# PE transposes of gathered rows and batch sums split into two 64-row halves, with the vector copies out of PSUM laid out to match

A Trainium2 kernel in raw Bass, reviewed for correctness before it was run.

## The reference

~~~python
import numpy as np
import jax
import jax.numpy as jnp
def _softmax(x, axis=-1):
    return jax.nn.softmax(x, axis=axis)
def _gelu(x):
    return jax.nn.gelu(x, approximate=True)
def _silu(x):
    return jax.nn.silu(x)
def _sigmoid(x):
    return jax.nn.sigmoid(x)
def _layernorm(x, axis=-1, eps=1e-05):
    m = jnp.mean(x, axis=axis, keepdims=True)
    v = jnp.var(x, axis=axis, keepdims=True)
    return (x - m) / jnp.sqrt(v + eps)
def _scatter_add(tgt, idx, src, axis=0):
    return tgt.at[idx].add(src)
def _segment_sum(src, seg, n):
    return jax.ops.segment_sum(src, seg, n)
kernel_name = 'mk_dlrm_tower_d1_rec_r8_ef8a60'
def setup_inputs(seed: int=0):
    np.random.seed(seed)
    _w = jnp.asarray
    def _rec_inputs():
        import jax
        import jax.numpy as jnp
        _tk = jax.random.key(seed)
        dense_ctx = jax.random.normal(jax.random.fold_in(_tk, 190), (2048, 16), jnp.float32)
        ids = jnp.stack([jax.random.randint(jax.random.fold_in(_tk, 200 + f), (2048,), 0, v, jnp.int32) for f, v in enumerate([125000, 12500, 12500, 1250, 1250, 125000, 12500, 12500, 1000, 125000, 12500, 12500, 1000, 1000, 1250, 12500, 1000, 12500, 1250, 1000, 1000, 1250, 1000, 1250, 1000, 1250, 1000, 1000, 1000, 1250, 1250, 1000])], axis=1)
        tbl_0 = 0.05 * jax.random.normal(jax.random.fold_in(_tk, 500 + 0), (125000, 64), jnp.float32)
        tbl_1 = 0.05 * jax.random.normal(jax.random.fold_in(_tk, 500 + 1), (12500, 64), jnp.float32)
        tbl_2 = 0.05 * jax.random.normal(jax.random.fold_in(_tk, 500 + 2), (12500, 64), jnp.float32)
        tbl_3 = 0.05 * jax.random.normal(jax.random.fold_in(_tk, 500 + 3), (1250, 64), jnp.float32)
        tbl_4 = 0.05 * jax.random.normal(jax.random.fold_in(_tk, 500 + 4), (1250, 64), jnp.float32)
        tbl_5 = 0.05 * jax.random.normal(jax.random.fold_in(_tk, 500 + 5), (125000, 64), jnp.float32)
        tbl_6 = 0.05 * jax.random.normal(jax.random.fold_in(_tk, 500 + 6), (12500, 64), jnp.float32)
        tbl_7 = 0.05 * jax.random.normal(jax.random.fold_in(_tk, 500 + 7), (12500, 64), jnp.float32)
        tbl_8 = 0.05 * jax.random.normal(jax.random.fold_in(_tk, 500 + 8), (1000, 64), jnp.float32)
        tbl_9 = 0.05 * jax.random.normal(jax.random.fold_in(_tk, 500 + 9), (125000, 64), jnp.float32)
        tbl_10 = 0.05 * jax.random.normal(jax.random.fold_in(_tk, 500 + 10), (12500, 64), jnp.float32)
        tbl_11 = 0.05 * jax.random.normal(jax.random.fold_in(_tk, 500 + 11), (12500, 64), jnp.float32)
        tbl_12 = 0.05 * jax.random.normal(jax.random.fold_in(_tk, 500 + 12), (1000, 64), jnp.float32)
        tbl_13 = 0.05 * jax.random.normal(jax.random.fold_in(_tk, 500 + 13), (1000, 64), jnp.float32)
        tbl_14 = 0.05 * jax.random.normal(jax.random.fold_in(_tk, 500 + 14), (1250, 64), jnp.float32)
        tbl_15 = 0.05 * jax.random.normal(jax.random.fold_in(_tk, 500 + 15), (12500, 64), jnp.float32)
        tbl_16 = 0.05 * jax.random.normal(jax.random.fold_in(_tk, 500 + 16), (1000, 64), jnp.float32)
        tbl_17 = 0.05 * jax.random.normal(jax.random.fold_in(_tk, 500 + 17), (12500, 64), jnp.float32)
        tbl_18 = 0.05 * jax.random.normal(jax.random.fold_in(_tk, 500 + 18), (1250, 64), jnp.float32)
        tbl_19 = 0.05 * jax.random.normal(jax.random.fold_in(_tk, 500 + 19), (1000, 64), jnp.float32)
        tbl_20 = 0.05 * jax.random.normal(jax.random.fold_in(_tk, 500 + 20), (1000, 64), jnp.float32)
        tbl_21 = 0.05 * jax.random.normal(jax.random.fold_in(_tk, 500 + 21), (1250, 64), jnp.float32)
        tbl_22 = 0.05 * jax.random.normal(jax.random.fold_in(_tk, 500 + 22), (1000, 64), jnp.float32)
        tbl_23 = 0.05 * jax.random.normal(jax.random.fold_in(_tk, 500 + 23), (1250, 64), jnp.float32)
        tbl_24 = 0.05 * jax.random.normal(jax.random.fold_in(_tk, 500 + 24), (1000, 64), jnp.float32)
        tbl_25 = 0.05 * jax.random.normal(jax.random.fold_in(_tk, 500 + 25), (1250, 64), jnp.float32)
        tbl_26 = 0.05 * jax.random.normal(jax.random.fold_in(_tk, 500 + 26), (1000, 64), jnp.float32)
        tbl_27 = 0.05 * jax.random.normal(jax.random.fold_in(_tk, 500 + 27), (1000, 64), jnp.float32)
        tbl_28 = 0.05 * jax.random.normal(jax.random.fold_in(_tk, 500 + 28), (1000, 64), jnp.float32)
        tbl_29 = 0.05 * jax.random.normal(jax.random.fold_in(_tk, 500 + 29), (1250, 64), jnp.float32)
        tbl_30 = 0.05 * jax.random.normal(jax.random.fold_in(_tk, 500 + 30), (1250, 64), jnp.float32)
        tbl_31 = 0.05 * jax.random.normal(jax.random.fold_in(_tk, 500 + 31), (1000, 64), jnp.float32)
        _rk = jax.random.fold_in(_tk, 7)
        W_top1 = 0.0441942 * jax.random.normal(jax.random.fold_in(_tk, 801), (512, 512), jnp.float32)
        W_top2 = 0.0441942 * jax.random.normal(jax.random.fold_in(_tk, 802), (512, 256), jnp.float32)
        W_top3 = 0.0625 * jax.random.normal(jax.random.fold_in(_tk, 803), (256, 1), jnp.float32)
        b_top1 = jnp.zeros((512,), jnp.float32)
        b_top2 = jnp.zeros((256,), jnp.float32)
        return (dense_ctx, ids, tbl_0, tbl_1, tbl_2, tbl_3, tbl_4, tbl_5, tbl_6, tbl_7, tbl_8, tbl_9, tbl_10, tbl_11, tbl_12, tbl_13, tbl_14, tbl_15, tbl_16, tbl_17, tbl_18, tbl_19, tbl_20, tbl_21, tbl_22, tbl_23, tbl_24, tbl_25, tbl_26, tbl_27, tbl_28, tbl_29, tbl_30, tbl_31, W_top1, b_top1, W_top2, b_top2, W_top3)
    dense_ctx, ids, tbl_0, tbl_1, tbl_2, tbl_3, tbl_4, tbl_5, tbl_6, tbl_7, tbl_8, tbl_9, tbl_10, tbl_11, tbl_12, tbl_13, tbl_14, tbl_15, tbl_16, tbl_17, tbl_18, tbl_19, tbl_20, tbl_21, tbl_22, tbl_23, tbl_24, tbl_25, tbl_26, tbl_27, tbl_28, tbl_29, tbl_30, tbl_31, W_top1, b_top1, W_top2, b_top2, W_top3 = _rec_inputs()
    def _L0_rec_setup():
        import jax, jax.numpy as jnp
        import numpy as np
        B, F, E = (512, 32, 64)
        P = F * (F - 1) // 2
        key = jax.random.key(seed)
        k1, k2 = jax.random.split(key)
        x = jax.random.normal(k1, (B, F, E), dtype=jnp.float32)
        kernel = jax.random.normal(k2, (E, P, E), dtype=jnp.float32) * 0.05
        return {'x': x, 'kernel': kernel}
    _L0_rec_all = _L0_rec_setup()
    _L0_rec_in = {k: v for k, v in _L0_rec_all.items() if k in ('kernel',)}
    del _L0_rec_all
    return {'dense_ctx': dense_ctx, 'ids': ids, 'tbl_0': tbl_0, 'tbl_1': tbl_1, 'tbl_2': tbl_2, 'tbl_3': tbl_3, 'tbl_4': tbl_4, 'tbl_5': tbl_5, 'tbl_6': tbl_6, 'tbl_7': tbl_7, 'tbl_8': tbl_8, 'tbl_9': tbl_9, 'tbl_10': tbl_10, 'tbl_11': tbl_11, 'tbl_12': tbl_12, 'tbl_13': tbl_13, 'tbl_14': tbl_14, 'tbl_15': tbl_15, 'tbl_16': tbl_16, 'tbl_17': tbl_17, 'tbl_18': tbl_18, 'tbl_19': tbl_19, 'tbl_20': tbl_20, 'tbl_21': tbl_21, 'tbl_22': tbl_22, 'tbl_23': tbl_23, 'tbl_24': tbl_24, 'tbl_25': tbl_25, 'tbl_26': tbl_26, 'tbl_27': tbl_27, 'tbl_28': tbl_28, 'tbl_29': tbl_29, 'tbl_30': tbl_30, 'tbl_31': tbl_31, 'W_top1': W_top1, 'b_top1': b_top1, 'W_top2': W_top2, 'b_top2': b_top2, 'W_top3': W_top3, 'L0_rec_kernel': _L0_rec_in['kernel']}
def reference(dense_ctx, ids, tbl_0, tbl_1, tbl_2, tbl_3, tbl_4, tbl_5, tbl_6, tbl_7, tbl_8, tbl_9, tbl_10, tbl_11, tbl_12, tbl_13, tbl_14, tbl_15, tbl_16, tbl_17, tbl_18, tbl_19, tbl_20, tbl_21, tbl_22, tbl_23, tbl_24, tbl_25, tbl_26, tbl_27, tbl_28, tbl_29, tbl_30, tbl_31, W_top1, b_top1, W_top2, b_top2, W_top3, L0_rec_kernel):
    import jax
    import jax.numpy as jnp
    def _L0_rec_ref(x, kernel):
        import jax, jax.numpy as jnp
        import numpy as np
        B, F, E = (512, 32, 64)
        P = F * (F - 1) // 2
        nf = x.shape[1]
        row_idx, col_idx = np.triu_indices(nf, k=1)
        p = x[:, row_idx, :]
        q = x[:, col_idx, :]
        kp = jnp.einsum('bpe,fpe,bpf->bp', p, kernel, q)
        return kp
    e = jnp.stack([tbl_0[ids[:, 0]], tbl_1[ids[:, 1]], tbl_2[ids[:, 2]], tbl_3[ids[:, 3]], tbl_4[ids[:, 4]], tbl_5[ids[:, 5]], tbl_6[ids[:, 6]], tbl_7[ids[:, 7]], tbl_8[ids[:, 8]], tbl_9[ids[:, 9]], tbl_10[ids[:, 10]], tbl_11[ids[:, 11]], tbl_12[ids[:, 12]], tbl_13[ids[:, 13]], tbl_14[ids[:, 14]], tbl_15[ids[:, 15]], tbl_16[ids[:, 16]], tbl_17[ids[:, 17]], tbl_18[ids[:, 18]], tbl_19[ids[:, 19]], tbl_20[ids[:, 20]], tbl_21[ids[:, 21]], tbl_22[ids[:, 22]], tbl_23[ids[:, 23]], tbl_24[ids[:, 24]], tbl_25[ids[:, 25]], tbl_26[ids[:, 26]], tbl_27[ids[:, 27]], tbl_28[ids[:, 28]], tbl_29[ids[:, 29]], tbl_30[ids[:, 30]], tbl_31[ids[:, 31]]], axis=1)
    z = _L0_rec_ref(e, L0_rec_kernel)
    z = z.reshape(z.shape[0], -1)
    h = jnp.concatenate([z, dense_ctx], axis=1)
    h = jnp.maximum(h @ W_top1 + b_top1, 0.0)
    h = jnp.maximum(h @ W_top2 + b_top2, 0.0)
    y = h @ W_top3
    return y
_drawn_inputs = setup_inputs
def setup_inputs(seed=0):
    import zlib
    import numpy as np
    out = dict(_drawn_inputs(seed))
    spreads = {'b_top1': (0.0, 0.1), 'b_top2': (0.0, 0.1)}
    factors = {'tbl_0': 6.413,
     'tbl_1': 5.931,
     'tbl_2': 5.79,
     'tbl_3': 5.841,
     'tbl_4': 4.74,
     'tbl_5': 6.029,
     'tbl_6': 5.631,
     'tbl_7': 5.011,
     'tbl_8': 5.646,
     'tbl_9': 5.807,
     'tbl_10': 5.564,
     'tbl_11': 5.427,
     'tbl_12': 5.258,
     'tbl_13': 5.173,
     'tbl_14': 5.735,
     'tbl_15': 5.652,
     'tbl_16': 5.334,
     'tbl_17': 5.952,
     'tbl_18': 5.013,
     'tbl_19': 5.405,
     'tbl_20': 5.226,
     'tbl_21': 5.622,
     'tbl_22': 5.976,
     'tbl_23': 5.897,
     'tbl_24': 5.938,
     'tbl_25': 5.478,
     'tbl_26': 5.614,
     'tbl_27': 5.534,
     'tbl_28': 5.855,
     'tbl_29': 5.589,
     'tbl_30': 5.66,
     'tbl_31': 6.04}
    for name, (base, spread) in spreads.items():
        noise = np.random.default_rng([zlib.crc32(name.encode()), seed]).standard_normal(out[name].shape)
        drawn = base * np.exp(spread * noise) if base else spread * noise
        out[name] = jnp.asarray(drawn.astype(out[name].dtype))
    for name, factor in factors.items():
        out[name] = (out[name] * factor).astype(out[name].dtype)
    return out
~~~

## The kernel before

This version passed the check below.

~~~python
import itertools
from contextlib import ExitStack
import concourse.bass as bass
from concourse import mybir
F32 = mybir.dt.float32
I32 = mybir.dt.int32
ALU = mybir.AluOpType
ACT = mybir.ActivationFunctionType
B, F, E = 2048, 32, 64
DENSE, H1, H2 = 16, 512, 256
P = 128
N = 512
TILES = N // P
CHUNKS = B // N
SEGMENTS = ((0, 0, 2), (0, 2, 4), (1, 0, 4), (2, 0, 4), (3, 0, 4))
PAIRS = F // 2
KEPT = 4
ROW_RING = 4
XT_RING = 22
Y_RING = 3
PRODUCT_RING = 4
BATCH_RING = 4
Z_RING = 4
SPECIALS = PAIRS // 4
BATCH_Q = tuple(range(KEPT, PAIRS))
MIXED = 4
SPECIAL_BEHIND = {5: 0, 8: 1, 12: 2}
GRAIN = 4
DVE_SHARE = (7, 4, 5, 6, 5)
BURSTS = (
    "05010 11020 22040 31010 01010 30010 42010 40010 32040 40020 34040 40010 61000 24040 32040 42030",
    "30020 43030 40020 42050 60000 30010 32000 42000 30000 50010 32351T 42440 41140 41001 51200 40000",
    "31002 40240 42130 40130 42241 41130 41130 40130 40020 40130 40140 42010 42010 42010 40040 42000T",
    "40140 42130 40130 41140 42330 41130 41230 40240 40110 40130 41100 40130 41130 40141 42001 42340",
    "41001 40230 42130 40140T 41230 41230 40130 42131 41340 41330 40130 40020 40132 40140 40230 40130",
    "40100 50200 30000T",
)
def chunk(g):
    return SEGMENTS[g][0]
def tiles(g):
    return range(SEGMENTS[g][1], SEGMENTS[g][2])
def half(g):
    return len(tiles(g)) < TILES
def columns(g):
    return slice(SEGMENTS[g][1] * P, SEGMENTS[g][2] * P)
def first_of(c):
    return min(g for g in range(len(SEGMENTS)) if chunk(g) == c)
def last_of(c):
    return max(g for g in range(len(SEGMENTS)) if chunk(g) == c)
def stored_duos():
    duos = []
    for q in range(1, PAIRS):
        duos += [("block", s, q) for s in range(q)]
        if q % 4 == 3:
            duos.append(("special", q // 4, None))
    return duos
def duo_order():
    duos = []
    for q in range(1, PAIRS):
        own = [("block", s, q) for s in range(q) if s >= KEPT or q not in BATCH_Q]
        if 1 < q < KEPT:
            own[0:2] = own[1], own[0]
        if q in SPECIAL_BEHIND:
            own.append(("special", SPECIAL_BEHIND[q], None))
        elif q == PAIRS - 1:
            own.insert(4, ("special", SPECIALS - 1, None))
        duos += own
    return duos
STORED = stored_duos()
PLACE = {duo: d for d, duo in enumerate(STORED)}
DUO = duo_order()
DUOS = len(DUO)
QUADS = DUOS // 2
Z_QUADS = P // 8
Z_BANKS = -(-QUADS // Z_QUADS)
LAST_ROWS = 2 * (QUADS - (Z_BANKS - 1) * Z_QUADS)
PIECES = [(0, 4)] + [(d, d + 8) for d in range(4, len(STORED), 8)]
LAYERS = ([(1, n, kb) for n in range(4) for kb in range(4)] + [(2, n, kb) for n in range(2) for kb in range(4)]
          + [(3, 0, kb) for kb in range(2)])
GROUPS = 7
BANK_ENDS = [min(QUADS, Z_QUADS * (kb + 1)) - 1 for kb in range(Z_BANKS)]
def top_pair(duo):
    return duo[2] if duo[0] == "block" else 4 * duo[1] + 3
def units_of(g, quad):
    pair = (2 * quad, 2 * quad + 1)
    if half(g) and all(DUO[a][0] == "block" for a in pair):
        return [("quad", g, quad)]
    return [("duo", g, a) for a in pair]
def unit_duos(unit):
    return (unit[2],) if unit[0] == "duo" else (2 * unit[2], 2 * unit[2] + 1)
def burst_order(bursts):
    units = [unit for g in range(len(SEGMENTS)) for quad in range(QUADS) for unit in units_of(g, quad)]
    pairs = [(g, q) for g in range(len(SEGMENTS)) for q in range(PAIRS)]
    steps, layers, batches, quads, towers = [], [], [], [], 0
    def take(queue, count):
        assert count <= len(queue)
        taken = queue[:count]
        del queue[:count]
        return taken
    for burst in bursts:
        duos, turns, before, fill, behind = map(int, burst[:5])
        for unit in take(units, duos):
            steps.append(unit)
            if unit[0] == "quad" or unit[2] % 2:
                quads.append((unit[1], unit_duos(unit)[-1] // 2))
        steps += take(layers, before)
        turned = take(pairs, turns)
        batches += [("batch", g, q, t) for g, q in turned if q in BATCH_Q for t in tiles(g)]
        while turned:
            g, q = turned[0]
            count = 2 if turned[1:2] == [(g, q + 1)] and (chunk(g) * PAIRS + q + 1) % XT_RING else 1
            steps.append(("turn", g, tuple(q for _, q in take(turned, count))))
        if burst[5:]:
            steps.append(("turn_batch", towers))
            towers += 1
        steps += take(batches, fill)
        steps += take(layers, behind)
        for g, quad in take(quads, len(quads)):
            if quad == (Z_BANKS - 1) * Z_QUADS:
                steps.append(("mix", g))
            steps.append(("sum", g, quad))
            if quad == QUADS - 1 and g == last_of(chunk(g)) and chunk(g) < CHUNKS - 1:
                layers += [("layer", chunk(g)) + piece for piece in LAYERS]
    assert not (units or pairs or batches or layers or quads) and towers == CHUNKS
    return steps
ORDER = burst_order(" ".join(BURSTS).split())
UNIT = [step for step in ORDER if step[0] in ("duo", "quad", "batch", "turn", "turn_batch")]
UNIT_OF = {step: g for g, step in enumerate(UNIT)}
TURN_OF = {(unit[1], q): g for g, unit in enumerate(UNIT) if unit[0] == "turn" for q in unit[2]}
DUO_UNIT = {(unit[1], a): unit for unit in UNIT if unit[0] in ("duo", "quad") for a in unit_duos(unit)}
PRODUCT = [unit for unit in UNIT if unit[0] in ("duo", "quad")]
PRODUCT_OF = {unit: n for n, unit in enumerate(PRODUCT)}
SUM_OF = {step[1:]: n for n, step in enumerate(step for step in ORDER if step[0] == "sum")}
BATCH = [unit for unit in UNIT if unit[0] == "batch"]
BATCH_OF = {unit: n for n, unit in enumerate(BATCH)}
DVE_SUMS = {unit for n, unit in enumerate(BATCH) if n % DVE_SHARE[unit[1]] == 1}
VECTOR_SUMS = list(itertools.accumulate(unit in DVE_SUMS for unit in BATCH))
def field_pair(duo, bank, half):
    kind, s, q = duo
    if kind == "block":
        return 2 * q + bank, 2 * s + half
    a, b, c, d = range(4 * s, 4 * s + 4)
    if bank:
        return (2 * b + 1, 2 * b) if half else (2 * a + 1, 2 * a)
    return (2 * c, 2 * c + 1) if half else (2 * d, 2 * d + 1)
def z_rows():
    def batch_pairs(q):
        return [(i, 2 * q + bank) for bank in range(2) for i in range(2 * KEPT)]
    rows = []
    for kb in range(Z_BANKS):
        for r in range(P):
            column_tile, s, half = r // 32, r % 32 // 2, r % 2
            quad = kb * Z_QUADS + s
            if quad < QUADS:
                duo = DUO[2 * quad + column_tile // 2]
                rows.append(tuple(sorted(field_pair(duo, column_tile % 2, half))))
            else:
                mixed = batch_pairs(BATCH_Q[column_tile]) + [4 * column_tile + i for i in range(4)]
                rows.append(mixed[r % 32 - LAST_ROWS])
    for q in BATCH_Q[MIXED:]:
        rows += batch_pairs(q)
    return rows
def dlrm_tower(nc, ids, tables, pair_kernel, dense, w1, b1, w2, b2, w3, out):
    with ExitStack() as ctx:
        def psum(name, shape):
            return ctx.enter_context(nc.psum_tensor(name, shape, F32))
        def sem(name):
            return ctx.enter_context(nc.semaphore(name))
        def sb(name, shape, dt=F32):
            return ctx.enter_context(nc.sbuf_tensor(name, shape, dt))
        kernel_sb = sb("kernel_sb", [P, len(STORED), 2 * E])
        xt = sb("xt", [P, XT_RING, N])
        special = sb("special", [P, 2, N])
        kept_rows = sb("kept_rows", [P, 2, TILES, 2 * KEPT, E])
        rows = sb("rows", [P, ROW_RING, TILES, 2, E])
        products = sb("products", [P, PRODUCT_RING, 2, N])
        batch_products = sb("batch_products", [P, BATCH_RING, 2, 2 * KEPT, E])
        z_batch = sb("z_batch", [P, TILES, 2, P])
        z_turned = sb("z_turned", [P, N])
        z_sb = sb("z_sb", [P, Z_RING, N])
        w1_sb = sb("w1_sb", [P, 4, H1])
        w2_sb = sb("w2_sb", [P, 4, H2])
        w3_sb = sb("w3_sb", [P, 2, 32])
        b1_sb = sb("b1_sb", [P, 4])
        b2_sb = sb("b2_sb", [P, 2])
        h1_sb = sb("h1_sb", [P, 4, N])
        h2_sb = sb("h2_sb", [P, 2, N])
        idx = sb("idx", [P, B // P, F], I32)
        identity = sb("identity", [P, P])
        selector = sb("selector", [P, 62])
        y_ps = [psum(f"y_ps{i}", [P, 2, N]) for i in range(Y_RING)]
        sum_ps = psum("sum_ps", [P, N])
        layer_ps = psum("layer_ps", [P, N])
        ids_landed = [sem(f"ids_landed{i}") for i in range(2)]
        kept_landed = [[sem(f"kept_landed{lane}_{q}") for q in range(KEPT)] for lane in range(2)]
        rows_landed = [[sem(f"rows_landed{lane}_{i}") for i in range(ROW_RING)] for lane in range(2)]
        identity_cleared = sem("identity_cleared")
        identity_made = sem("identity_made")
        selector_cleared = sem("selector_cleared")
        selector_made = sem("selector_made")
        z_cleared = sem("z_cleared")
        kernel_landed = [sem(f"kernel_landed{i}") for i in range(len(PIECES))]
        weights_landed = sem("weights_landed")
        dense_landed = sem("dense_landed")
        special_landed = sem("special_landed")
        unit_ready = sem("unit_ready")
        unit_done = sem("unit_done")
        quad_summed = sem("quad_summed")
        batch_summed = {"vector": sem("batch_summed_dve"), "scalar": sem("batch_summed_act")}
        mixed = sem("mixed")
        bank_kept = sem("bank_kept")
        layer_ready = sem("layer_ready")
        layer_kept = sem("layer_kept")
        out_written = sem("out_written")
        def slot_of(g, q):
            return (chunk(g) * PAIRS + q) % XT_RING
        def x_of(g, q):
            return xt[:, slot_of(g, q), columns(g)]
        def rows_of(g, q, t):
            if q < KEPT:
                return kept_rows[:, chunk(g) % 2, t, 2 * q:2 * q + 2]
            return rows[:, (q - KEPT) % ROW_RING, t]
        def lane(g):
            return int(SEGMENTS[g][1] > 0)
        def landed(g, q):
            return kept_landed[lane(g)][q] if q < KEPT else rows_landed[lane(g)][(q - KEPT) % ROW_RING]
        def landings(g, q):
            uses, own = (1, 1) if q < KEPT else ((PAIRS - KEPT) // ROW_RING, (q - KEPT) // ROW_RING + 1)
            before = sum(len(tiles(i)) for i in range(g) if lane(i) == lane(g))
            return 2 * 16 * (uses * before + own * len(tiles(g)))
        def z_of(c, kb):
            return z_sb[:, (c * Z_BANKS + kb) % Z_RING] if kb < Z_BANKS else z_turned[:]
        def batch_sums(unit):
            n = BATCH_Q.index(unit[2])
            if n < MIXED:
                return z_batch[:, unit[3], 0, 32 * n + LAST_ROWS:32 * n + LAST_ROWS + 16]
            return z_batch[:, unit[3], 1, 16 * (n - MIXED):16 * (n - MIXED) + 16]
        def half_place(a):
            return int(DUO[a][1] > DUO[a ^ 1][1])
        def product_of(g, a):
            unit = DUO_UNIT[g, a]
            first = half_place(a) * (N // 2) if unit[0] == "quad" else 0
            return PRODUCT_OF[unit] % PRODUCT_RING, slice(first, first + len(tiles(g)) * P)
        def batch_owner(unit):
            return "vector" if unit in DVE_SUMS else "scalar"
        def batches_summed(owner, upto):
            by_vector = VECTOR_SUMS[upto]
            return by_vector if owner == "vector" else upto + 1 - by_vector
        def last_batch(g, blocks):
            return max(n for n, unit in enumerate(BATCH) if unit[1] == g and unit[2] in blocks)
        def tower_bank(c, layer, n):
            if c < CHUNKS - 1 or layer == 3:
                return layer_ps[:]
            return y_ps[n // 2][:, n % 2] if layer == 1 else y_ps[2][:, n]
        def out_row(c):
            return 32 * (c % 4)
        def group(c, layer, n):
            return c * GROUPS + {1: n, 2: 4 + n, 3: 6}[layer]
        block = ctx.enter_context(nc.Block())
        @block.gpsimd
        def _(pool):
            nc.gpsimd.memset(identity[:], 0.0).then_inc(identity_cleared, 1)
            pool.wait_ge(identity_cleared, 1)
            nc.gpsimd.affine_select(out=identity[:], in_=identity[:], compare_op=ALU.not_equal, fill=1.0, base=0,
                                    pattern=[[-1, P]], channel_multiplier=1).then_inc(identity_made, 1)
            for g in range(len(SEGMENTS)):
                c, before = chunk(g), first_of(chunk(g)) - 1
                if g == 0:
                    pool.wait_ge(ids_landed[0], 16)
                elif g == first_of(1):
                    pool.wait_ge(ids_landed[1], 16)
                for q in range(PAIRS):
                    if q < KEPT and c >= 2:
                        pool.wait_ge(unit_done, max(UNIT_OF[unit] for unit in BATCH if chunk(unit[1]) == c - 2) + 1)
                    elif q >= KEPT + ROW_RING:
                        pool.wait_ge(unit_ready, TURN_OF[g, q - ROW_RING] + 1)
                    elif q >= KEPT and c:
                        pool.wait_ge(unit_ready, TURN_OF[before, q - ROW_RING + PAIRS - KEPT] + 1)
                    for h in range(2):
                        j = 2 * q + h
                        for t in tiles(g):
                            n = c * TILES + t
                            pool.indirect_dma_start(rows_of(g, q, t)[:, h, :], None, tables[j],
                                                    bass.IndirectOffsetOnAxis(ap=idx[:, n, j:j + 1], axis=0)
                                                    ).then_inc(landed(g, q), 16)
        @block.sync
        def _(sp):
            sp.dma_start(idx[:, 0:TILES], ids[:, 0:TILES]).then_inc(ids_landed[0], 16)
            for p, (lo, hi) in enumerate(PIECES):
                sp.dma_start(kernel_sb[:, lo:hi, :], pair_kernel[:, lo:hi, :]).then_inc(kernel_landed[p], 16)
                if p == 3:
                    sp.dma_start(idx[:, TILES:], ids[:, TILES:]).then_inc(ids_landed[1], 16)
            for dst, src in ((w1_sb, w1), (w2_sb, w2), (w3_sb, w3), (b1_sb, b1), (b2_sb, b2)):
                sp.dma_start(dst[:], src).then_inc(weights_landed, 16)
            def place_dense(c):
                first = c * TILES
                for m in range(4):
                    sp.dma_start(z_batch[:, :, 0, 32 * m + 32 - 4:32 * m + 32],
                                 dense[:, first:first + TILES, 4 * m:4 * m + 4]).then_inc(dense_landed, 16)
            def place_special(g, u):
                n = g * SPECIALS + u
                if n:
                    before = DUO_UNIT[(n - 1) // SPECIALS, DUO.index(("special", (n - 1) % SPECIALS, None))]
                    sp.wait_ge(unit_done, UNIT_OF[before] + 1)
                sp.wait_ge(unit_done, TURN_OF[g, 4 * u + 3] + 1)
                low, high, cols = slice(0, E), slice(E, P), columns(g)
                sp.dma_start(special[low, 1, cols], x_of(g, 4 * u)[low, :]).then_inc(special_landed, 16)
                sp.dma_start(special[high, 1, cols], x_of(g, 4 * u + 1)[low, :]).then_inc(special_landed, 16)
                sp.dma_start(special[high, 0, cols], x_of(g, 4 * u + 2)[high, :]).then_inc(special_landed, 16)
                sp.dma_start(special[low, 0, cols], x_of(g, 4 * u + 3)[high, :]).then_inc(special_landed, 16)
            def write_out(c):
                sp.wait_ge(layer_kept, group(c, 3, 0) + 1)
                row = out_row(c)
                sp.dma_start(out[:, c * N:c * N + N], z_turned[row:row + 1, :]).then_inc(out_written, 16)
            sp.wait_ge(z_cleared, 1)
            place_dense(0)
            for step in ORDER:
                if step[0] == "turn":
                    for q in step[2]:
                        if q % 4 == 3:
                            place_special(step[1], q // 4)
                elif step[0] == "mix" and step[1] == last_of(chunk(step[1])) and chunk(step[1]) < CHUNKS - 1:
                    sp.wait_ge(mixed, step[1] + 1)
                    place_dense(chunk(step[1]) + 1)
                elif step == ("layer", step[1]) + LAYERS[-1]:
                    write_out(step[1])
            write_out(CHUNKS - 1)
            sp.wait_ge(out_written, CHUNKS * 16)
        @block.tensor
        def _(pe):
            low, high = slice(0, E), slice(E, P)
            def turn(y, g, pairs):
                for n, q in enumerate(pairs):
                    pe.wait_ge(landed(g, q), landings(g, q))
                    for m, t in enumerate(tiles(g)):
                        last = nc.tensor.transpose(y[:, n, m * P:(m + 1) * P],
                                                   rows_of(g, q, t).rearrange("p h e -> p (h e)"), identity[:])
                last.then_inc(unit_ready, 1)
            def wait_for_batches(g, blocks):
                upto = last_batch(g, blocks)
                pe.wait_ge(batch_summed["scalar"], batches_summed("scalar", upto))
                if batches_summed("vector", upto):
                    pe.wait_ge(batch_summed["vector"], batches_summed("vector", upto))
            def turn_batch(y, c):
                for g in range(first_of(c), last_of(c) + 1):
                    wait_for_batches(g, BATCH_Q)
                for t in range(TILES):
                    last = nc.tensor.transpose(y[:, 0, t * P:(t + 1) * P], z_batch[:, t, 1, :], identity[:])
                last.then_inc(unit_ready, 1)
            def mix(g):
                pe.wait_ge(bank_kept, (g + 1) * Z_BANKS - 1)
                wait_for_batches(g, BATCH_Q[:MIXED])
                pe.wait_ge(dense_landed, (chunk(g) + 1) * 4 * 16)
                pe.wait_ge(z_cleared, 1)
                for t in tiles(g):
                    last = nc.tensor.matmul(sum_ps[:, t * P:(t + 1) * P], z_batch[:, t, 0, :], identity[:],
                                            start=(t == tiles(g)[0]), stop=False)
                last.then_inc(mixed, 1)
            def duo(y, g, a):
                kind, s, q = DUO[a]
                d, y = PLACE[DUO[a]], y[:, :, 0:len(tiles(g)) * P]
                if kind == "block":
                    nc.tensor.matmul(y[:, 0, :], kernel_sb[low, d, :], x_of(g, q)[low, :], start=True, stop=True)
                    last = nc.tensor.matmul(y[:, 1, :], kernel_sb[high, d, :], x_of(g, q)[high, :], start=True, stop=True)
                else:
                    nc.tensor.matmul(y[low, 0, :], kernel_sb[low, d, low], x_of(g, 4 * s + 3)[low, :], start=True, stop=True)
                    nc.tensor.matmul(y[low, 1, :], kernel_sb[high, d, low], x_of(g, 4 * s)[high, :], start=True, stop=True)
                    nc.tensor.matmul(y[high, 0, :], kernel_sb[low, d, high], x_of(g, 4 * s + 2)[low, :],
                                     start=True, stop=True)
                    last = nc.tensor.matmul(y[high, 1, :], kernel_sb[high, d, high], x_of(g, 4 * s + 1)[high, :],
                                            start=True, stop=True)
                last.then_inc(unit_ready, 1)
            def quad(y, g, number):
                for a in (2 * number, 2 * number + 1):
                    d, q, place = PLACE[DUO[a]], DUO[a][2], slice(half_place(a) * (N // 2), half_place(a) * (N // 2) + N // 2)
                    nc.tensor.matmul(y[:, 0, place], kernel_sb[low, d, :], x_of(g, q)[low, :], start=True, stop=True)
                    last = nc.tensor.matmul(y[:, 1, place], kernel_sb[high, d, :], x_of(g, q)[high, :], start=True, stop=True)
                last.then_inc(unit_ready, 1)
            def batch(y, g, q, t):
                d, samples = PLACE["block", 0, q], slice(t * P, t * P + P)
                x = xt[:, slot_of(g, q), samples]
                nc.tensor.matmul(y[:, 0, :], x[low, :],
                                 kernel_sb[low, d:d + KEPT, :].rearrange("p d f -> p (d f)"), start=True, stop=True)
                nc.tensor.matmul(y[:, 1, :], x[high, :],
                                 kernel_sb[high, d:d + KEPT, :].rearrange("p d f -> p (d f)"),
                                 start=True, stop=True).then_inc(unit_ready, 1)
            def add_up(g, quad):
                pe.wait_ge(unit_done, UNIT_OF[DUO_UNIT[g, 2 * quad + 1]] + 1)
                kb, s = quad // Z_QUADS, quad % Z_QUADS
                if s == 0 and g * Z_BANKS + kb >= 1:
                    pe.wait_ge(bank_kept, g * Z_BANKS + kb)
                last_bank = kb == Z_BANKS - 1
                for m in range(4):
                    slot, place = product_of(g, 2 * quad + m // 2)
                    last = nc.tensor.matmul(sum_ps[32 * m:32 * m + 32, columns(g)], selector[:, 30 - 2 * s:62 - 2 * s],
                                            products[:, slot, m % 2, place],
                                            start=(s == 0 and not last_bank), stop=(quad in BANK_ENDS))
                last.then_inc(quad_summed, 1)
            def layer(c, l, n, kb):
                if kb == 0 and group(c, l, n):
                    pe.wait_ge(layer_kept, group(c, l, n))
                if l == 1:
                    if n == 0 and kb == 0 and c == 0:
                        pe.wait_ge(weights_landed, 5 * 16)
                    if n == 0 and kb < Z_BANKS:
                        pe.wait_ge(bank_kept, last_of(c) * Z_BANKS + kb + 1)
                    elif n == 0:
                        pe.wait_ge(unit_done, UNIT_OF["turn_batch", c] + 1)
                    last = nc.tensor.matmul(layer_ps[:], w1_sb[:, kb, n * P:n * P + P], z_of(c, kb),
                                            start=(kb == 0), stop=(kb == 3))
                elif l == 2:
                    last = nc.tensor.matmul(layer_ps[:], w2_sb[:, kb, n * P:n * P + P], h1_sb[:, kb],
                                            start=(kb == 0), stop=(kb == 3))
                else:
                    last = nc.tensor.matmul(layer_ps[out_row(c):out_row(c) + 32], w3_sb[:, kb, :], h2_sb[:, kb],
                                            start=(kb == 0), stop=(kb == 1))
                if kb == 3 or l == 3 and kb == 1:
                    last.then_inc(layer_ready, 1)
            def last_tower(c):
                pe.wait_ge(unit_done, len(UNIT))
                pe.wait_ge(bank_kept, (last_of(c) + 1) * Z_BANKS - 1)
                early = [kb for kb in range(4) if kb != Z_BANKS - 1]
                for n in range(4):
                    for kb in early:
                        nc.tensor.matmul(tower_bank(c, 1, n), w1_sb[:, kb, n * P:n * P + P], z_of(c, kb),
                                         start=(kb == 0), stop=False)
                pe.wait_ge(bank_kept, (last_of(c) + 1) * Z_BANKS)
                for n in range(4):
                    nc.tensor.matmul(tower_bank(c, 1, n), w1_sb[:, Z_BANKS - 1, n * P:n * P + P], z_of(c, Z_BANKS - 1),
                                     start=False, stop=True).then_inc(layer_ready, 1)
                for kb in range(4):
                    pe.wait_ge(layer_kept, group(c, 1, kb) + 1)
                    for n in range(2):
                        last = nc.tensor.matmul(tower_bank(c, 2, n), w2_sb[:, kb, n * P:n * P + P], h1_sb[:, kb],
                                                start=(kb == 0), stop=(kb == 3))
                        if kb == 3:
                            last.then_inc(layer_ready, 1)
                for kb in range(2):
                    pe.wait_ge(layer_kept, group(c, 2, kb) + 1)
                    last = nc.tensor.matmul(layer_ps[out_row(c):out_row(c) + 32], w3_sb[:, kb, :], h2_sb[:, kb],
                                            start=(kb == 0), stop=(kb == 1))
                last.then_inc(layer_ready, 1)
            pe.wait_ge(identity_made, 1)
            pe.wait_ge(selector_made, 2)
            turned, pieces, g = 0, 0, 0
            for step in ORDER:
                kind = step[0]
                if kind == "sum":
                    add_up(step[1], step[2])
                    continue
                if kind == "mix":
                    mix(step[1])
                    continue
                if kind == "layer":
                    layer(*step[1:])
                    continue
                y = y_ps[g % Y_RING]
                if g >= Y_RING:
                    pe.wait_ge(unit_done, g - Y_RING + 1)
                if kind in ("duo", "quad", "batch"):
                    duos = [] if kind == "batch" else [DUO[a] for a in unit_duos(step)]
                    pairs = [step[2]] if kind == "batch" else [top_pair(of) for of in duos]
                    needed = max(TURN_OF[step[1], q] for q in pairs) + 1
                    if needed > turned:
                        turned = needed
                        pe.wait_ge(unit_done, turned)
                    place = max([PLACE[of] for of in duos] or [PLACE["block", KEPT - 1, step[2]]])
                    while pieces < len(PIECES) and PIECES[pieces][0] <= place:
                        pe.wait_ge(kernel_landed[pieces], 16)
                        pieces += 1
                if kind == "duo":
                    duo(y, *step[1:])
                elif kind == "quad":
                    quad(y, *step[1:])
                elif kind == "batch":
                    batch(y, *step[1:])
                elif kind == "turn":
                    turn(y, *step[1:])
                else:
                    turn_batch(y, step[1])
                g += 1
            last_tower(CHUNKS - 1)
        @block.scalar
        def _(act):
            def copy(dst, src):
                return nc.scalar.activation(dst, src, ACT.Copy)
            def copy_bank(g, kb):
                act.wait_ge(quad_summed, SUM_OF[g, BANK_ENDS[kb]] + 1)
                c = chunk(g)
                if c and kb == 1:
                    act.wait_ge(layer_ready, group(c - 1, 1, 3) + 1)
                copy(z_of(c, kb)[:, columns(g)], sum_ps[:, columns(g)]).then_inc(bank_kept, 1)
            def keep_layer(c, l, n):
                act.wait_ge(layer_ready, group(c, l, n) + 1)
                bank = tower_bank(c, l, n)
                if l == 1:
                    nc.scalar.activation(h1_sb[:, n], bank, ACT.Relu, bias=b1_sb[:, n:n + 1]).then_inc(layer_kept, 1)
                elif l == 2:
                    nc.scalar.activation(h2_sb[:, n], bank, ACT.Relu, bias=b2_sb[:, n:n + 1]).then_inc(layer_kept, 1)
                else:
                    row = out_row(c)
                    copy(z_turned[row:row + 32], bank[row:row + 32, :]).then_inc(layer_kept, 1)
            def sum_pair(unit, column):
                n = BATCH_OF[unit]
                if column == 0:
                    act.wait_ge(unit_done, UNIT_OF[unit] + 1)
                    if chunk(unit[1]) and unit[2:] == (BATCH_Q[0], 0):
                        act.wait_ge(mixed, unit[1])
                    if chunk(unit[1]) and unit[2:] == (BATCH_Q[MIXED], 0):
                        act.wait_ge(unit_ready, UNIT_OF["turn_batch", chunk(unit[1]) - 1] + 1)
                product = batch_products[:, n % BATCH_RING, column // 8, column % 8, :]
                last = nc.scalar.activation(product, product, ACT.Copy, accum_out=batch_sums(unit)[:, column:column + 1])
                if column == 15:
                    last.then_inc(batch_summed["scalar"], 1)
            act.wait_ge(weights_landed, 5 * 16)
            open_sums, g = [], 0
            for step in ORDER:
                kind = step[0]
                if kind == "sum" and step[2] in BANK_ENDS:
                    copy_bank(step[1], step[2] // Z_QUADS)
                elif kind == "layer" and (step[4] == 3 or step[2:] == LAYERS[-1]):
                    keep_layer(*step[1:4])
                if kind == "batch" and BATCH_OF[step] >= BATCH_RING:
                    due = [pair for pair in open_sums if BATCH_OF[pair[0]] <= BATCH_OF[step] - BATCH_RING]
                    for unit, column in due:
                        sum_pair(unit, column)
                    del open_sums[:len(due)]
                if kind == "batch" and step not in DVE_SUMS:
                    open_sums += [(step, column) for column in range(16)]
                ready = [pair for pair in open_sums if UNIT_OF[pair[0]] + 2 <= g][:GRAIN]
                for unit, column in ready:
                    sum_pair(unit, column)
                del open_sums[:len(ready)]
                if kind in ("duo", "quad", "batch", "turn", "turn_batch"):
                    g += 1
            for n in range(4):
                keep_layer(CHUNKS - 1, 1, n)
            for n in range(2):
                keep_layer(CHUNKS - 1, 2, n)
            keep_layer(CHUNKS - 1, 3, 0)
        @block.vector
        def _(dve):
            nc.vector.memset(selector[:], 0.0).then_inc(selector_cleared, 1)
            dve.wait_ge(selector_cleared, 1)
            nc.vector.memset(selector[0:E, 30:31], 1.0).then_inc(selector_made, 1)
            nc.vector.memset(selector[E:P, 31:32], 1.0).then_inc(selector_made, 1)
            nc.vector.memset(z_batch[:, :, 0, :], 0.0).then_inc(z_cleared, 1)
            def sum_batch(unit):
                dve.wait_ge(unit_done, UNIT_OF[unit] + 1)
                if chunk(unit[1]) and unit[2] < BATCH_Q[MIXED]:
                    dve.wait_ge(mixed, unit[1])
                nc.vector.tensor_reduce(batch_sums(unit),
                                        batch_products[:, BATCH_OF[unit] % BATCH_RING].rearrange("p b i e -> p (b i) e"),
                                        mybir.AxisListType.X, ALU.add).then_inc(batch_summed["vector"], 1)
            open_sums = []
            for step in ORDER:
                kind = step[0]
                if kind == "sum":
                    for unit in open_sums:
                        sum_batch(unit)
                    open_sums = []
                if kind in ("sum", "mix", "layer"):
                    continue
                g = UNIT_OF[step]
                y = y_ps[g % Y_RING]
                dve.wait_ge(unit_ready, g + 1)
                if kind in ("duo", "quad"):
                    n, duos = PRODUCT_OF[step], unit_duos(step)
                    if n >= PRODUCT_RING:
                        old = PRODUCT[n - PRODUCT_RING]
                        dve.wait_ge(quad_summed, SUM_OF[old[1], unit_duos(old)[0] // 2] + 1)
                    of, s, _ = DUO[duos[0]]
                    into, cols = products[:, n % PRODUCT_RING], columns(step[1])
                    size = len(tiles(step[1])) * P
                    if kind == "quad":
                        lower, upper = sorted(slot_of(step[1], DUO[a][1]) for a in duos)
                        by = xt[:, lower:upper + 1:upper - lower, cols].unsqueeze(1).to_broadcast([P, 2, 2, size])
                        nc.vector.tensor_tensor(into.rearrange("p b (d n) -> p b d n", d=2),
                                                y[:].rearrange("p b (d n) -> p b d n", d=2), by, ALU.mult).then_inc(unit_done, 1)
                    else:
                        if of == "block":
                            by = x_of(step[1], s).unsqueeze(1).to_broadcast([P, 2, size])
                        else:
                            dve.wait_ge(special_landed, 4 * 16 * (step[1] * SPECIALS + s + 1))
                            by = special[:, :, cols]
                        nc.vector.tensor_tensor(into[:, :, 0:size], y[:, :, 0:size], by, ALU.mult).then_inc(unit_done, 1)
                elif kind == "batch":
                    c, t = chunk(step[1]), step[3]
                    n = BATCH_OF[step]
                    if n >= BATCH_RING:
                        if BATCH[n - BATCH_RING] in open_sums:
                            sum_batch(open_sums.pop(0))
                        owner = batch_owner(BATCH[n - BATCH_RING])
                        dve.wait_ge(batch_summed[owner], batches_summed(owner, n - BATCH_RING))
                    by = kept_rows[:, c % 2, t].rearrange("p i e -> p (i e)").unsqueeze(1).to_broadcast([P, 2, N])
                    into = batch_products[:, n % BATCH_RING].rearrange("p b i e -> p b (i e)")
                    nc.vector.tensor_tensor(into, y[:], by, ALU.mult).then_inc(unit_done, 1)
                    if step in DVE_SUMS:
                        open_sums.append(step)
                elif kind == "turn":
                    pairs, size = step[2], len(tiles(step[1])) * P
                    slot = slot_of(step[1], pairs[0])
                    nc.vector.tensor_copy(xt[:, slot:slot + len(pairs), columns(step[1])],
                                          y[:, 0:len(pairs), 0:size]).then_inc(unit_done, 1)
                else:
                    if step[1]:
                        dve.wait_ge(out_written, step[1] * 16)
                    nc.vector.tensor_copy(z_turned[:], y[:, 0, :]).then_inc(unit_done, 1)
def kernel(**inputs):
    import numpy as np
    import concourse.bacc as bacc
    from concourse.bass_utils import run_bass_kernel_spmd
    pair_number = {}
    for i in range(F):
        for j in range(i + 1, F):
            pair_number[i, j] = len(pair_number)
    ids = np.ascontiguousarray(np.asarray(inputs["ids"]).reshape(B // P, P, F).transpose(1, 0, 2))
    by_pair = np.asarray(inputs["L0_rec_kernel"]).transpose(1, 0, 2)
    pair_kernel = np.empty((2, E, len(STORED), 2, E), np.float32)
    for d, duo in enumerate(STORED):
        for bank in range(2):
            for half in range(2):
                moving, by = field_pair(duo, bank, half)
                own = by_pair[pair_number[by, moving]] if by < moving else by_pair[pair_number[moving, by]].T
                pair_kernel[bank, :, d, half, :] = own
    pair_kernel = pair_kernel.reshape(P, len(STORED), 2 * E)
    pairs = len(pair_number)
    w1_rows = [pair_number[r] if isinstance(r, tuple) else pairs + r for r in z_rows()]
    w1 = np.ascontiguousarray(np.asarray(inputs["W_top1"])[w1_rows].reshape(4, P, H1).transpose(1, 0, 2))
    w2 = np.ascontiguousarray(np.asarray(inputs["W_top2"]).reshape(4, P, H2).transpose(1, 0, 2))
    w3 = np.ascontiguousarray(np.broadcast_to(np.asarray(inputs["W_top3"]).reshape(2, P).T[:, :, None], (P, 2, 32)))
    b1 = np.ascontiguousarray(np.asarray(inputs["b_top1"]).reshape(4, P).T)
    b2 = np.ascontiguousarray(np.asarray(inputs["b_top2"]).reshape(2, P).T)
    dense = np.ascontiguousarray(np.asarray(inputs["dense_ctx"]).reshape(B // P, P, DENSE).transpose(1, 0, 2))
    arrays = {"ids": ids, "pair_kernel": pair_kernel, "dense": dense, "w1": w1, "b1": b1, "w2": w2, "b2": b2, "w3": w3}
    for f in range(F):
        arrays[f"tbl_{f}"] = np.ascontiguousarray(inputs[f"tbl_{f}"])
    nc = bacc.Bacc("TRN2", target_bir_lowering=False, num_devices=1)
    ap = {n: nc.dram_tensor(n + "_dram", a.shape, mybir.dt.from_np(a.dtype), kind="ExternalInput").ap()
          for n, a in arrays.items()}
    out = nc.dram_tensor("out_dram", (1, B), F32, kind="ExternalOutput").ap()
    dlrm_tower(nc, ap["ids"], [ap[f"tbl_{f}"] for f in range(F)], ap["pair_kernel"], ap["dense"], ap["w1"], ap["b1"],
               ap["w2"], ap["b2"], ap["w3"], out)
    r = run_bass_kernel_spmd(nc, [{n + "_dram": a for n, a in arrays.items()}], core_ids=[0])
    return r.results[0]["out_dram"].reshape(B, 1)
~~~

## The change

Each 128x128 transpose becomes two transposes of 64 sample rows, one on the lower half of the PE array's rows and one on the upper half, so that the two can run side by side. The two halves of a concurrent couple write different banks of the unit's PSUM buffer. When two field pairs are turned together, the order crosses the banks and the old column layout is kept. A lone pair and the batch sums place lower halves in bank 0 and upper halves in bank 1, and the vector copy interleaves them on the way to SBUF.

~~~diff
--- before.py
+++ after.py
@@ -328,14 +328,23 @@
             sp.wait_ge(out_written, CHUNKS * 16)
         @block.tensor
         def _(pe):
             low, high = slice(0, E), slice(E, P)
+            def turn_half(into, rows_of_tile, part):
+                return nc.tensor.transpose(into, rows_of_tile[part, :], identity[part, part])
             def turn(y, g, pairs):
-                for n, q in enumerate(pairs):
+                for q in pairs:
                     pe.wait_ge(landed(g, q), landings(g, q))
-                    for m, t in enumerate(tiles(g)):
-                        last = nc.tensor.transpose(y[:, n, m * P:(m + 1) * P],
-                                                   rows_of(g, q, t).rearrange("p h e -> p (h e)"), identity[:])
+                for m, t in enumerate(tiles(g)):
+                    x = [rows_of(g, q, t).rearrange("p h e -> p (h e)") for q in pairs]
+                    if len(pairs) == 2:
+                        turn_half(y[:, 0, m * P:m * P + E], x[0], low)
+                        turn_half(y[:, 1, m * P + E:m * P + P], x[1], high)
+                        turn_half(y[:, 1, m * P:m * P + E], x[1], low)
+                        last = turn_half(y[:, 0, m * P + E:m * P + P], x[0], high)
+                    else:
+                        turn_half(y[:, 0, m * E:m * E + E], x[0], low)
+                        last = turn_half(y[:, 1, m * E:m * E + E], x[0], high)
                 last.then_inc(unit_ready, 1)
             def wait_for_batches(g, blocks):
                 upto = last_batch(g, blocks)
                 pe.wait_ge(batch_summed["scalar"], batches_summed("scalar", upto))
@@ -344,9 +353,10 @@
             def turn_batch(y, c):
                 for g in range(first_of(c), last_of(c) + 1):
                     wait_for_batches(g, BATCH_Q)
                 for t in range(TILES):
-                    last = nc.tensor.transpose(y[:, 0, t * P:(t + 1) * P], z_batch[:, t, 1, :], identity[:])
+                    turn_half(y[:, 0, t * E:t * E + E], z_batch[:, t, 1, :], low)
+                    last = turn_half(y[:, 1, t * E:t * E + E], z_batch[:, t, 1, :], high)
                 last.then_inc(unit_ready, 1)
             def mix(g):
                 pe.wait_ge(bank_kept, (g + 1) * Z_BANKS - 1)
                 wait_for_batches(g, BATCH_Q[:MIXED])
@@ -544,8 +554,10 @@
             dve.wait_ge(selector_cleared, 1)
             nc.vector.memset(selector[0:E, 30:31], 1.0).then_inc(selector_made, 1)
             nc.vector.memset(selector[E:P, 31:32], 1.0).then_inc(selector_made, 1)
             nc.vector.memset(z_batch[:, :, 0, :], 0.0).then_inc(z_cleared, 1)
+            def by_halves(columns_of_tiles):
+                return columns_of_tiles.rearrange("p (t b n) -> p b t n", b=2, n=E)
             def sum_batch(unit):
                 dve.wait_ge(unit_done, UNIT_OF[unit] + 1)
                 if chunk(unit[1]) and unit[2] < BATCH_Q[MIXED]:
                     dve.wait_ge(mixed, unit[1])
@@ -599,14 +611,19 @@
                         open_sums.append(step)
                 elif kind == "turn":
                     pairs, size = step[2], len(tiles(step[1])) * P
                     slot = slot_of(step[1], pairs[0])
-                    nc.vector.tensor_copy(xt[:, slot:slot + len(pairs), columns(step[1])],
-                                          y[:, 0:len(pairs), 0:size]).then_inc(unit_done, 1)
+                    if len(pairs) == 2:
+                        into, turned = xt[:, slot:slot + 2, columns(step[1])], y[:, :, 0:size]
+                    else:
+                        into, turned = by_halves(xt[:, slot, columns(step[1])]), y[:, :, 0:size // 2]
+                        turned = turned.rearrange("p b (t n) -> p b t n", n=E)
+                    nc.vector.tensor_copy(into, turned).then_inc(unit_done, 1)
                 else:
                     if step[1]:
                         dve.wait_ge(out_written, step[1] * 16)
-                    nc.vector.tensor_copy(z_turned[:], y[:, 0, :]).then_inc(unit_done, 1)
+                    nc.vector.tensor_copy(by_halves(z_turned[:]), y[:, :, 0:N // 2].rearrange("p b (t n) -> p b t n", n=E)
+                                          ).then_inc(unit_done, 1)
 def kernel(**inputs):
     import numpy as np
     import concourse.bacc as bacc
     from concourse.bass_utils import run_bass_kernel_spmd
~~~

## The check

The check is the build for the chip, then a run in the instruction-level simulator with its race detector on. The run must end, and the outputs must be finite and agree with the reference within bounds. The ways it can end:

A. it passes
B. a data race: two accesses to the same memory (SBUF, PSUM or DRAM) that nothing orders, a PSUM bank conflict among them
C. a semaphore race: a wait that different increments can meet, or an increment or clear that is not ordered with a wait and can change what the wait sees
D. deadlock or hang: instructions wait on each other for ever, whether the build finds the cycle, the simulator stops, or the run times out
E. NaN or inf turns up in an output or on the way
F. wrong values: finite, but they differ from the reference by more than the check allows
G. a read of memory that was never written or still holds another tile's data, or an access out of bounds
H. the build refuses the kernel: no space, an operand or instruction that the hardware rules do not allow, or a check of the builder such as low-precision accumulation
I. the chip stops the program with an error

## The review, before the run

**PSUM banks between row tiles (highest risk).** The Trainium skill's PSUM page says that different row tiles must not write one bank at the same time, and that software must keep them apart.
- A lone pair and `turn_batch` send `low` only to `y[:, 0]` and `high` only to `y[:, 1]`. No bank sees both row tiles, as in `batch`, `duo` and `quad`.
- The two-pair branch issues (low, bank 0), (high, bank 1), (low, bank 1), (high, bank 0) for each tile. Each couple is disjoint, but the second and third instructions share bank 1 across row tiles. The fourth shares bank 0 with the next tile's first.
- The second could still be streaming when the third starts. No semaphore separates them, only PE program order.
- Each transpose brings a fresh 128-column stationary operand for only 64 moving columns. By the TensorE page's formula the load is about 107 ns, against 27 to 53 ns of streaming. Serial loads would therefore keep the neighbours apart, though the code does not enforce that.
- The bytes are disjoint and all on one engine, so an ordinary ordering check has nothing to report. Only a check specific to row tiles would.

**Transpose operands.** Input is `[64, 128]`, `identity[part, part]` is `[64, 64]` and output is `[128, 64]`. For `high`, both inputs start at partition 64, and the diagonal block of the identity is itself an identity. The 64-row base-64 geometry is already used by `kernel_sb[high, d, :]`. All dtypes are fp32.

**Two-pair layout.** Sample `m*P + r` goes to column `m*P + r` in bank n for pair n: low to `m*P:m*P + E`, high to `m*P + E:m*P + P`. The copy from `y[:, :, 0:size]` is the same as before.

**Lone-pair layout.** PSUM holds `y[p, b, t*64 + n]`. `by_halves` maps (b, t, n) to column `t*128 + b*64 + n`. With four tiles both sides are `[128, 2, 4, 64]`; with the two-tile segments both are `[128, 2, 2, 64]`. `m` counts from 0 in PSUM, and `columns(g)` supplies the SBUF offset, including 256 for segment 1. Three free dimensions match what the `quad` product already uses.

**`turn_batch`.** Four tiles fill columns 0:256 of both banks, and the copy reads `y[:, :, 0:N // 2]`. It covers all 512 columns of `z_turned`, so nothing is left unwritten.

**Written bits.** Several transposes share a bank, each opening its own group. Bits may be cleared, but data stays and nothing accumulates. The previous version packed four transposes in a bank the same way.

**Semaphore counts.** Each unit still gives one `unit_ready` from its last PE instruction and one `unit_done` from its copy. PE matmuls complete in program order, so the last one covers both banks. The `special` unit relied on this with both row halves. Waits on `g - Y_RING + 1` still protect both banks of a reused `y_ps`.

**Landing waits and hangs.** Both pairs are now awaited before the first transpose. The units that Pool's gather for q+1 waits for are all earlier ones: the turn of q-3, a turn of the previous chunk, or the batches of two chunks before. The old code also needed both landings before its single increment, so no cycle appears. Thresholds are unchanged.

**Buffer reuse.** Row slots are released by `unit_ready` after the unit's final transpose. Reuse of `z_batch[:, :, 1, :]` waits on the `turn_batch` unit. `z_turned` still waits on `out_written` before being overwritten. DVE reads a `y` only after `unit_ready`, while PE moves on to other banks.

**Numerics and bounds.** Transposes move values, and no sum changes order. The highest PSUM column used is 511 in the two-pair case and 255 otherwise.

The place that deserves the least trust is the two-pair issue order, where adjacent instructions from opposite row halves meet in one bank. The remaining suspicions are closed by the quoted code.

Chances: A 0.59, B 0.26, C 0.01, D 0.02, E 0.01, F 0.03, G 0.01, H 0.05, I 0.02.

Forecast: A

## The result

The version failed with a data race.

~~~text
PsumBankConflict: PSUM bank conflict (core 0): PE WRITE(y_ps0) and the earlier PE WRITE(y_ps0) both use PSUM bank 1, partitions 0-31, and nothing orders them: the earlier instruction is PE instruction #2 and engine PE is only synchronized with PE instructions through #0. PSUM collision: two Tensor Engine matmuls from different row tiles (stationary operands at SBUF partitions 64 and 0, tiling mode 64x128) write the same PSUM bank quadrant (partitions 0-127 and 0-127) without ordering. The PE array runs different row tiles of one tiling mode concurrently; on trn2 this is NRT error 1004 (PSUM_COLLISION) at 4 or more fp32 columns per matmul and silently wrong sums at 1-2 columns. Order the two with a semaphore wait, or put them on different banks. (neuron-cc's scheduler fences such pairs, in a pass concourse does not run; Tile serializes the accesses to each PSUM bank.)
Prior Instruction I-1835 :  PE Matmult out=[dt.float32@y_ps0_set+576:[[1024, 128], [1, 64]]] in=[dt.float32@identity_set+8256:[[128, 64], [1, 64]], dt.float32@kept_rows_set+262272:[[4096, 64], [1, 128]]] start_tensor_calc=True stop_tensor_calc=True is_transpose=True tile_size=(64, 128) tile_position=(64, 0) 
Current Instruction I-1836 :  PE Matmult out=[dt.float32@y_ps0_set+512:[[1024, 128], [1, 64]]] in=[dt.float32@identity_set:[[128, 64], [1, 64]], dt.float32@kept_rows_set+128:[[4096, 64], [1, 128]]] start_tensor_calc=True stop_tensor_calc=True is_transpose=True tile_size=(64, 128) tile_position=(0, 0) 
~~~

## The repair

A later version passed the same check. Against the failing version:

~~~diff
--- before.py
+++ after.py
@@ -332,18 +332,12 @@
             def turn_half(into, rows_of_tile, part):
                 return nc.tensor.transpose(into, rows_of_tile[part, :], identity[part, part])
             def turn(y, g, pairs):
-                for q in pairs:
+                for n, q in enumerate(pairs):
                     pe.wait_ge(landed(g, q), landings(g, q))
-                for m, t in enumerate(tiles(g)):
-                    x = [rows_of(g, q, t).rearrange("p h e -> p (h e)") for q in pairs]
-                    if len(pairs) == 2:
-                        turn_half(y[:, 0, m * P:m * P + E], x[0], low)
-                        turn_half(y[:, 1, m * P + E:m * P + P], x[1], high)
-                        turn_half(y[:, 1, m * P:m * P + E], x[1], low)
-                        last = turn_half(y[:, 0, m * P + E:m * P + P], x[0], high)
-                    else:
-                        turn_half(y[:, 0, m * E:m * E + E], x[0], low)
-                        last = turn_half(y[:, 1, m * E:m * E + E], x[0], high)
+                    for m, t in enumerate(tiles(g)):
+                        x, place = rows_of(g, q, t).rearrange("p h e -> p (h e)"), (n * len(tiles(g)) + m) * E
+                        turn_half(y[:, 0, place:place + E], x, low)
+                        last = turn_half(y[:, 1, place:place + E], x, high)
                 last.then_inc(unit_ready, 1)
             def wait_for_batches(g, blocks):
                 upto = last_batch(g, blocks)
@@ -612,11 +606,12 @@
                 elif kind == "turn":
                     pairs, size = step[2], len(tiles(step[1])) * P
                     slot = slot_of(step[1], pairs[0])
-                    if len(pairs) == 2:
-                        into, turned = xt[:, slot:slot + 2, columns(step[1])], y[:, :, 0:size]
+                    into = xt[:, slot:slot + len(pairs), columns(step[1])]
+                    if len(pairs) == 1:
+                        into, turned = by_halves(into[:, 0]), y[:, :, 0:size // 2].rearrange("p b (t n) -> p b t n", n=E)
                     else:
-                        into, turned = by_halves(xt[:, slot, columns(step[1])]), y[:, :, 0:size // 2]
-                        turned = turned.rearrange("p b (t n) -> p b t n", n=E)
+                        into = into.rearrange("p s (t b n) -> p b s t n", b=2, n=E)
+                        turned = y[:, :, 0:size].rearrange("p b (s t n) -> p b s t n", s=2, n=E)
                     nc.vector.tensor_copy(into, turned).then_inc(unit_done, 1)
                 else:
                     if step[1]:
~~~

## Which parts matter

Each of these was run through the same check:

- only the part of the repair at lines 335 to 346 (from `for q in pairs:`) of the failing version: gave wrong values ("output 0 (2048, 1): relative error 9.165e-01 (under 2e-2 is asked for); farthest at (155, 0): 0.3462676405906677 for -0.13801386952400208")
- only the part of the repair at lines 615 to 619 (from `if len(pairs) == 2:`) of the failing version: failed with a data race, as before

## Why

**The fault.** The two-pair branch of `turn` writes each PSUM bank from both row tiles of the PE array, with nothing that orders the writes. For tile `m` it issues, in order:

1. `turn_half(y[:, 0, m * P:m * P + E], x[0], low)`: rows 0-63, bank 0.
2. `turn_half(y[:, 1, m * P + E:m * P + P], x[1], high)`: rows 64-127, bank 1.
3. `turn_half(y[:, 1, m * P:m * P + E], x[1], low)`: rows 0-63, bank 1.
4. `last = turn_half(y[:, 0, m * P + E:m * P + P], x[0], high)`: rows 64-127, bank 0.

**How the message arises.** Each `y_ps` tensor is `[P, 2, N]`, so bank 1 begins at element 512. The prior instruction writes at `y_ps0_set+576`, which is 512 + 64, with `tile_position=(64, 0)`. That is instruction 2 at `m = 0`. The current one writes at `y_ps0_set+512` with `tile_position=(0, 0)`, which is instruction 3.

The sources agree. A `kept_rows` partition holds 2·4·8·64 = 4096 elements. Offset 128 is `q = 1`, tile 0, and 262272 is 64·4096 + 128, the same rows from partition 64. The first burst, `05010`, turns five pairs, and the first `turn` step takes pairs 0 and 1 together into `y_ps[0]`. So the report comes from the first two-pair unit, at its first tile.

The output columns 0-63 and 64-127 of bank 1 do not overlap. The conflict is over bank and quadrant: both instructions write partitions 0-127 of one bank. The only waits ahead of them are on `landed` and other non-PE events, and the PE's only increment in the unit is on `last`. As the message says, the engine runs different row tiles of one tiling mode concurrently, so the checker does not count program order as ordering here.

Instructions 1 and 4 share bank 0 in the same way, and 4 meets the next tile's 1. The message printed does not name those.

**What removes it.** The repair at lines 335 to 346 sends every `low` transpose to `y[:, 0, place:place + E]` and every `high` one to `y[:, 1, place:place + E]`. Within a unit, each bank then has one row tile. With `place` at `(n * len(tiles(g)) + m) * E`, two pairs of four tiles fill 8·64 = 512 columns, exactly one bank. This is a cure: the conflicting accesses no longer exist.

**The other part.** The repair at lines 615 to 619 has no part in the race; alone, it failed with a data race as before. It is needed because the PSUM layout changed from bank per pair to bank per row half. The PE part alone gave wrong values, with relative error 9.165e-01, because the old copy `y[:, :, 0:size]` sent bank 0 to the first pair's slot and bank 1 to the second's. Bank 0 now holds the lower halves of both pairs. The new rearranges `p s (t b n) -> p b s t n` and `p b (s t n) -> p b s t n` put the samples back.

The lone-pair transposes keep their places, since `n = 0` gives `m * E`, and `turn_batch` is not touched by the repair. Both already kept one row tile per bank. Moving the `landed` waits back to each pair orders nothing between the unit's own PE instructions; it was not run alone.

**Not settled.** No run shows a semaphore wait between the couples, which the tool offers as the other way out. No hardware run is shown, so whether these short transposes really overlap is not shown either.

## On a chip

Harm is likely wherever the two transposes overlap: the Trainium skill's PSUM page records that TensorE writes from different row tiles of one tiling mode into one bank and quadrant raise error 1004 at four or more fp32 columns, and each transpose here writes 64. Whether transposes with a fresh stationary load each would overlap on silicon was not run.

## The review in hindsight

The review found the exact place and the rule, listed the four instructions, and noted that "the second and third instructions share bank 1 across row tiles" with only PE program order between them. It still chose A and gave B 0.26.

The step that went wrong is "Serial loads would therefore keep the neighbours apart, though the code does not enforce that." It assumed that weight loads are serial. The Trainium skill's TensorE page says a load can be pulled ahead of running matmuls when the row groups differ, as `low` and `high` do. An estimate of timing also cannot stand in for an ordering.

The next step, "an ordinary ordering check has nothing to report", judged the conflict by bytes. The check names PSUM bank conflicts, and those go by bank and quadrant. The review had itself conceded that a check specific to row tiles would object.

The kernel gave a further sign. In `duo`, its special form included, and in `quad` and `batch`, operands from `low` write only bank 0 and operands from `high` only bank 1. The two-pair branch is the one place that breaks this pattern. The race came at the first unit, so that run tested none of the layout, count and reuse checks. The lone-pair and `turn_batch` layouts and the semaphore counts are kept in the repaired version, which passed.

## What to carry to other kernels

When a PE operation is split into row tiles, list for each PSUM bank and quadrant which row tiles of one tiling mode write it between two waits on the PE's own completion (or explicit drains), and allow only one. Check neighbouring couples as well as the members of one couple. When the bank assignment changes, change the copy out of PSUM with it: here the PE half of the repair alone gave wrong values.
